# A change to a kernel

A Trainium2 kernel in raw Bass for eight cores. Each change is traced through the code before it is run; then its result is given, and at the end why.

## The inputs

From the reference program:

~~~python
kernel_name = 'mk_cond_resid_d1_seqx_r4_a0b8fd'
_drawn_inputs = setup_inputs
def setup_inputs(seed: int=0):
    np.random.seed(seed)
    _w = jnp.asarray
    def _rec_inputs():
        import jax
        import jax.numpy as jnp
        _rk = jax.random.key(seed)
        x = -0.000125 + 0.9999 * jax.random.normal(jax.random.fold_in(_rk, 1), (32, 256, 256), jnp.float32)
        _lenS = 256 - jax.random.randint(jax.random.fold_in(_rk, 7), (32,), 0, max(1, 256 // 4) + 1, jnp.int32)
        _lenS2 = 256 - jax.random.randint(jax.random.fold_in(_rk, 8), (32,), 0, max(1, 256 // 4) + 1, jnp.int32)
        cond_1024 = -0.00493535 + 1.00056 * jax.random.normal(jax.random.fold_in(_rk, 11), (32, 256), jnp.float32)
        return (x, cond_1024)
    x, cond_1024 = _rec_inputs()
    def _L0_cond_setup():
        import jax, jax.numpy as jnp
        import numpy as np
        import math
        N, T, D, H = (64, 128, 256, 256)
        key = jax.random.key(seed)
        k1, k2, k3, k4 = jax.random.split(key, 4)
        x = jax.random.normal(k1, (N, T, D), dtype=jnp.float32)
        h0 = jax.random.normal(k2, (N, H), dtype=jnp.float32)
        Wx = jax.random.normal(k3, (D, 4 * H), dtype=jnp.float32) / math.sqrt(D)
        Wh = jax.random.normal(k4, (H, 4 * H), dtype=jnp.float32) / math.sqrt(H)
        b = jnp.zeros((4 * H,), dtype=jnp.float32)
        return {'x': x, 'h0': h0, 'Wx': Wx, 'Wh': Wh, 'b': b}
    _L0_cond_all = _L0_cond_setup()
    _L0_cond_in = {k: v for k, v in _L0_cond_all.items() if k in ('Wx', 'Wh', 'b')}
    del _L0_cond_all
    return {'x': x, 'cond_1024': cond_1024, 'L0_cond_Wx': _L0_cond_in['Wx'], 'L0_cond_Wh': _L0_cond_in['Wh'], 'L0_cond_b': _L0_cond_in['b']}
def setup_inputs(seed=0):
    import zlib
    import numpy as np
    out = dict(_drawn_inputs(seed))
    spreads = {'L0_cond_b': (0.0, 0.1)}
    factors = {'cond_1024': 4.679}
    for name, (base, spread) in spreads.items():
        noise = np.random.default_rng([zlib.crc32(name.encode()), seed]).standard_normal(out[name].shape)
        drawn = base * np.exp(spread * noise) if base else spread * noise
        out[name] = jnp.asarray(drawn.astype(out[name].dtype))
    for name, factor in factors.items():
        out[name] = (out[name] * factor).astype(out[name].dtype)
    return out
~~~

## The kernel

This version passes the check below.

~~~python
from contextlib import ExitStack, contextmanager
import concourse.bass as bass
from concourse import mybir
F32 = mybir.dt.float32
F16 = mybir.dt.float16
BF16 = mybir.dt.bfloat16
F32R = mybir.dt.float32r
I32 = mybir.dt.int32
ACT = mybir.ActivationFunctionType
ALU = mybir.AluOpType
AX_X = mybir.AxisListType.X
CORES = 8
P = 128
B, T, D, H = 32, 256, 256, 256
GATES = 4
ROWS = B // CORES
SEGMENTS = 16
SEG_LEN = T // SEGMENTS
COLS = SEGMENTS * ROWS
BLOCKS = H // P
REGIONS = GATES * BLOCKS
GATE_I, GATE_F, GATE_O, GATE_G = range(GATES)
ORDER = tuple((gate, m) for m in range(BLOCKS) for gate in (GATE_I, GATE_F, GATE_G)) + ((GATE_O, 0), (GATE_O, 1))
R_IFG = (range(0, 3), range(3, 6))
R_O = range(6, 8)
PARTS = 3
HALF = SEG_LEN // 2
BANKS = 8
GATE_BANKS = 3
TILE_BANKS = BANKS - GATE_BANKS
BANK = 512
WARM_ENTRY = 8
WARM_UP = 20
BRIDGE = (3, 8)
TOP_BANK = 1
H_SCALE = 2.0 ** 14
W_TOP = 2.0 ** 14
W_LEAST = 2.0 ** -20
EXPONENT = 0x7F800000
TOLERANCE = 2.0 ** -19
DELTA_LIMIT = 2.0 ** -10 * H_SCALE
DELTA_CHUNK = 4
DELTA_CHUNKS = SEG_LEN // DELTA_CHUNK
PLAN = [(HALF, SEG_LEN), (0, 3 * SEG_LEN // 4), (0, 0), (0, 0)]
GENERAL = [(0, 0)] * SEGMENTS
COARSE_STEP, DIRECT_STEP, DELTA_STEP, GENERAL_STEP = range(4)
class Step:
    def __init__(self, t, sweep, place, kind, opens, last):
        self.t, self.sweep, self.place = t, sweep, place
        self.kind = kind
        self.coarse = kind == COARSE_STEP
        self.opens = opens
        self.last = last
        self.fresh = False
        self.h_count = 0
        self.hat_count = 0
        self.hat_needed = 0
def steps_of(plan, t0, sweep0, general):
    flat = [(n, place) for n, (first, _) in enumerate(plan) for place in range(first, SEG_LEN)]
    steps = []
    for at, (n, place) in enumerate(flat):
        kind = GENERAL_STEP if general else COARSE_STEP if place < plan[n][1] else DELTA_STEP
        if kind == DELTA_STEP and steps[-1].coarse:
            kind = DIRECT_STEP
        steps.append(Step(t0 + at, sweep0 + n, place, kind, place == plan[n][0] and sweep0 + n > 0, n == len(plan) - 1))
    for step, after in zip(steps, steps[1:]):
        step.fresh = after.kind in (COARSE_STEP, DIRECT_STEP)
    return steps
MAIN = steps_of(PLAN, 0, 0, False)
REST = steps_of(GENERAL, len(MAIN), len(PLAN), True)
LAST_SWEEP = len(PLAN) - 1
EXACT = [s for s in MAIN + REST if not s.fresh]
for number, s in enumerate(EXACT):
    s.h_count = number + 1
HATS = [s for s in MAIN if not s.fresh and s.sweep < LAST_SWEEP]
for number, s in enumerate(HATS):
    s.hat_count = number + 1
for s in MAIN:
    s.hat_needed = max([u.hat_count for u in HATS if u.place == s.place and u.sweep < s.sweep], default=0)
FULL_FROM = {next(s.t for s in MAIN if not s.coarse): REGIONS,
             next(s.t for s in MAIN if not s.coarse and s.place < HALF): 2 * REGIONS}
WLO_PIECES = 8
WLO_AT = 4
W_PIECES = 2 * BLOCKS
CUT_BY_DVE = 2
COARSE, FULL = ([(half, r, full) for half in (1, 0) for r in range(REGIONS)] for full in (False, True))
TILES = COARSE + FULL
NUMBER = [(FULL if full else COARSE).index((half, r, full)) + 1 for half, r, full in TILES]
PRODUCTS = [(tile, kind, k) for tile in range(REGIONS, len(TILES)) for kind in (("hi", "lo", "cross") if TILES[tile][2] else ("hi",))
            for k in range(BLOCKS)]
STEP_PRODUCTS = [0,0]+[4]*4+[7]*9+[6]*5+[3]
assert sum(STEP_PRODUCTS) == len(PRODUCTS)
def products_of(t):
    before = sum(STEP_PRODUCTS[:t])
    return PRODUCTS[before:before + STEP_PRODUCTS[t]] if t < len(STEP_PRODUCTS) else []
def tiles_done(t, full):
    return [tile for tile, kind, k in (products_of(t - 1) if t > 0 else [])
            if TILES[tile][2] == full and k == BLOCKS - 1 and kind == ("cross" if full else "hi")]
WHOLE, FEW, REST_OF_HALF = slice(0, HALF), slice(0, HALF // 2), slice(HALF // 2, HALF)
COPIES = {"act": [(0, WHOLE), (1, WHOLE), (4, FEW), (2, WHOLE), (5, FEW), (7, FEW), (6, REST_OF_HALF), (5, REST_OF_HALF), (3, REST_OF_HALF)],
          "dve": [(3, FEW), (6, FEW), (7, REST_OF_HALF), (4, REST_OF_HALF)]}
FIRST_PRODUCTS = [(0, tile) for tile in range(5)] + [(1, 0), (1, 1), (1, 2), (0, 5), (1, 3), (0, 6), (1, 4), (0, 7), (1, 5), (1, 6), (1, 7)]
LATER_COARSE = [tile for tile in range(REGIONS, len(TILES)) if not TILES[tile][2]]
for tile in LATER_COARSE:
    COPIES["act" if NUMBER[tile] % 2 else "dve"].append((tile, WHOLE))
COARSE_FROM = {1: (range(REGIONS), FEW), HALF // 2: (range(REGIONS), REST_OF_HALF), HALF: (LATER_COARSE, WHOLE)}
STORE_ENDS = (4, 8, 12, 14, 15, 16)
def lstm_residual(nc, x, h0, Wx, Wh, bias, eye, out):
    ctx = ExitStack()
    with ctx:
        def sb(name, shape, dt=F32):
            return ctx.enter_context(nc.sbuf_tensor(name, shape, dt))
        def sem(name):
            return ctx.enter_context(nc.semaphore(name))
        wx_raw = sb("wx_raw", [P, BLOCKS, REGIONS, P])
        wx_hi = sb("wx_hi", [P, BLOCKS, REGIONS, P], F32R)
        wx_lo = sb("wx_lo", [P, BLOCKS, REGIONS, P], F32R)
        wh_raw = sb("wh_raw", [P, BLOCKS, REGIONS, P])
        wh_hi = sb("wh_hi", [P, BLOCKS, REGIONS, P], F16)
        wh_lo = sb("wh_lo", [P, BLOCKS, REGIONS, P], F16)
        bias_sb = sb("bias_sb", [P, REGIONS])
        eye_sb = sb("eye_sb", [P, P])
        eye_scaled = sb("eye_scaled", [P, P], F32R)
        eye_coarse = sb("eye_coarse", [P, P], BF16)
        w_max_of = sb("w_max_of", [P, W_PIECES + 1])
        w_max = sb("w_max", [P, 1])
        row_pow2 = sb("row_pow2", [P, 1])
        top_pow2 = sb("top_pow2", [1, 1])
        w_pow2 = sb("w_pow2", [P, 1])
        w_inv = sb("w_inv", [P, 1])
        w_scale = sb("w_scale", [P, 1])
        w_unscale = sb("w_unscale", [P, 1])
        full_scale = sb("full_scale", [P, 1])
        un_scale = sb("un_scale", [P, 1])
        h0_sb = sb("h0_sb", [P, BLOCKS * ROWS])
        h0_scaled = sb("h0_scaled", [P, BLOCKS * ROWS])
        h0_rest = sb("h0_rest", [P, BLOCKS * ROWS])
        h0_parts = sb("h0_parts", [P, PARTS, BLOCKS * ROWS], BF16)
        x_sb = sb("x_sb", [P, SEG_LEN, BLOCKS, COLS])
        x_hi = sb("x_hi", [P, BLOCKS, SEG_LEN, COLS], F32R)
        x_lo = sb("x_lo", [P, BLOCKS, SEG_LEN, COLS], F32R)
        xw_coarse = sb("xw_coarse", [P, SEG_LEN, REGIONS, COLS], F16)
        xw_hi = sb("xw_hi", [P, SEG_LEN, REGIONS, COLS], F32R)
        xw_lo = sb("xw_lo", [P, SEG_LEN, REGIONS, COLS], F32R)
        y_sb = sb("y_sb", [P, SEG_LEN, BLOCKS, COLS])
        h_hi = sb("h_hi", [P, BLOCKS, ROWS + COLS], F16)
        h_lo = sb("h_lo", [P, BLOCKS, ROWS + COLS], F16)
        h_hat = sb("h_hat", [P, SEG_LEN, BLOCKS, ROWS + COLS], F16)
        delta = sb("delta", [P, SEG_LEN, BLOCKS, ROWS + COLS], F16)
        c = sb("c", [P, BLOCKS, ROWS + COLS])
        h_f32 = [sb(f"h_f32_{s}", [P, SEG_LEN, BLOCKS, COLS]) for s in range(2)]
        sig_if = sb("sig_if", [P, BLOCKS, 2, COLS])
        prod = sb("prod", [P, BLOCKS, 2, COLS])
        tanh_g = sb("tanh_g", [P, BLOCKS, COLS])
        sig_o = sb("sig_o", [P, BLOCKS, COLS])
        tanh_c = sb("tanh_c", [P, BLOCKS, COLS])
        c_before = sb("c_before", [P, BLOCKS, COLS])
        apart = sb("apart", [P, 2, BLOCKS, COLS - ROWS])
        delta_max = sb("delta_max", [P, DELTA_CHUNKS])
        agrees = sb("agrees", [P, 2 * BLOCKS * (COLS - ROWS) + DELTA_CHUNKS])
        below = sb("below", [P, 2, BLOCKS, COLS - ROWS])
        all_agree = sb("all_agree", [P, 1], BF16)
        ones = sb("ones", [P, BANK], BF16)
        verdict = sb("verdict", [1, 1], I32)
        table = sb("table", [1, 1])
        psum = ctx.enter_context(nc.psum_tensor("psum", [P, BANKS, BANK], F32))
        s_wx = [sem(f"wx{k}_loaded") for k in range(BLOCKS)]
        s_wh = [[sem(f"wh{k}{part}_loaded") for part in range(2)] for k in range(BLOCKS)]
        s_x = [sem(f"x{half}_loaded") for half in range(2)]
        s_bias = sem("bias_loaded")
        s_small = sem("h0_loaded")
        s_eye_in = sem("eye_loaded")
        s_ones = sem("ones_ready")
        s_zero = sem("states_zeroed")
        s_wmax = sem("w_max_ready")
        s_row = sem("row_powers_in_one_row")
        s_row_max = sem("largest_row_power_ready")
        s_all_max = sem("largest_power_in_all_rows")
        s_scale = sem("scale_steps")
        s_eye_coarse = sem("eye_coarse_ready")
        s_eye = sem("eye_scaled_ready")
        s_wxhi = {e: sem(f"wx_hi_by_{e}") for e in ("dve", "act")}
        s_wxlo = sem("wx_lo_ready")
        s_whi = {e: sem(f"wh_hi_by_{e}") for e in ("dve", "act")}
        s_wlo = sem("wh_lo_ready")
        s_h0 = sem("h0_split_steps")
        s_xhi = [[sem(f"x_hi{half}{k}_ready") for k in range(BLOCKS)] for half in range(2)]
        s_xlo = [sem(f"x_lo{half}_ready") for half in range(2)]
        s_coarse_tile = sem("coarse_projection_in_psum")
        s_coarse = {e: sem(f"xw_coarse_by_{e}") for e in COPIES}
        s_tile = sem("projection_in_psum")
        s_xwhi = sem("xw_hi_ready")
        s_xwlo = sem("xw_lo_ready")
        s_ifg = [sem(f"ifg{m}_in_psum") for m in range(BLOCKS)]
        s_o = sem("o_in_psum")
        s_tanh_g = [sem(f"tanh_g{m}_ready") for m in range(BLOCKS)]
        s_sig_if = [sem(f"sig_if{m}_ready") for m in range(BLOCKS)]
        s_sig_o = sem("sig_o_ready")
        s_tanh_c = [sem(f"tanh_c{m}_ready") for m in range(BLOCKS)]
        s_prod = [sem(f"prod{m}_ready") for m in range(BLOCKS)]
        s_c = [sem(f"c{m}_ready") for m in range(BLOCKS)]
        s_hi = [sem(f"h_or_delta{m}_ready") for m in range(BLOCKS)]
        s_hat = sem("h_hat_renewed")
        s_h = [sem(f"h_f32_{m}_ready") for m in range(BLOCKS)]
        s_lo = [sem(f"h_lo{m}_ready") for m in range(BLOCKS)]
        s_before = sem("c_before_ready")
        s_y = sem("y_ready")
        s_stored = sem("y_stored")
        s_delta_max = sem("largest_delta_ready")
        s_check = sem("comparison_steps")
        s_count = sem("agreeing_partitions_counted")
        s_verdict = sem("verdict_ready")
        block = ctx.enter_context(nc.Block())
        N_STORES = len(STORE_ENDS)
        def own(tile, m):
            return tile[:, m, ROWS:ROWS + COLS]
        def agrees_of(part):
            size = BLOCKS * (COLS - ROWS)
            return agrees[:, part * size:(part + 1) * size].rearrange("p (m c) -> p m c", m=BLOCKS)
        def gate_psum(bank):
            return psum[:, bank, 0:3 * COLS]
        def tile_psum(tile):
            bank = tile if tile < REGIONS else GATE_BANKS + tile % TILE_BANKS
            return psum[:, bank].rearrange("p (l c) -> p l c", c=COLS)
        def coarse_copied(engine, tiles, part):
            for by, copies in COPIES.items():
                counts = [n + 1 for n, (tile, piece) in enumerate(copies) if tile in tiles and piece.start < part.stop and part.start < piece.stop]
                if counts:
                    engine.wait_ge(s_coarse[by], counts[-1])
        def coarse_copy(tile, part):
            half, r, full = TILES[tile]
            return xw_coarse[:, places(half), r][:, part], tile_psum(tile)[:, part]
        def full_copied(engine, count):
            engine.wait_ge(s_xwlo, count)
        def places(half):
            return slice(half * HALF, (half + 1) * HALF)
        def gate_blocks(part):
            return slice(part * REGIONS // 2, (part + 1) * REGIONS // 2)
        opened = {}
        @contextmanager
        def general_path(engine, name):
            opened[name] = nc.cur_bb
            engine.br("main_" + name)
            with nc.body("general_" + name, valid_engines=[engine.engine]):
                yield
                engine.br("agreed_" + name)
            nc.switch_bb("main_" + name)
        def leave_if_agreed(engine, name):
            engine.wait_ge(s_verdict, 1)
            agreeing = engine.alloc_register("agreeing")
            engine.reg_load(agreeing, verdict[0:1, 0:1])
            engine.br_lt(agreeing, P, on_true="general_" + name, on_false="agreed_" + name)
            nc.switch_bb("agreed_" + name, parent=opened[name])
        @block.sync
        def _(sp):
            def store_all(y_before, stores_before):
                start = 0
                for end in STORE_ENDS:
                    sp.wait_ge(s_y, y_before + end)
                    sp.dma_start(out[:, start:end], y_sb[:, start:end]).then_inc(s_stored, 16)
                    start = end
                sp.wait_ge(s_stored, 16 * (stores_before + N_STORES))
            with general_path(sp, "sp"):
                store_all(SEG_LEN, N_STORES)
            sp.dma_start(wx_raw[:, 0], Wx[:, 0]).then_inc(s_wx[0], 16)
            sp.dma_start(x_sb[:, places(1)], x[:, places(1)]).then_inc(s_x[1], 16)
            sp.dma_start(wx_raw[:, 1], Wx[:, 1]).then_inc(s_wx[1], 16)
            sp.dma_start(bias_sb[:, :], bias).then_inc(s_bias, 16)
            sp.dma_start(eye_sb[:, :], eye).then_inc(s_eye_in, 16)
            for k in range(BLOCKS):
                for part in range(2):
                    sp.dma_start(wh_raw[:, k, gate_blocks(part)], Wh[:, k, gate_blocks(part)]).then_inc(s_wh[k][part], 16)
            sp.dma_start(h0_sb[:, :], h0).then_inc(s_small, 16)
            sp.dma_start(x_sb[:, places(0)], x[:, places(0)]).then_inc(s_x[0], 16)
            store_all(0, 0)
            leave_if_agreed(sp, "sp")
            sp.nop()
        @block.gpsimd
        def _(pool):
            def run(steps):
                for s in steps:
                    h_of = h_f32[s.sweep % 2][:, s.place]
                    if s.last:
                        pool.wait_ge(s_h[0], s.h_count)
                        pool.wait_ge(s_h[1], s.h_count)
                        nc.gpsimd.tensor_tensor(y_sb[:, s.place], h_of, x_sb[:, s.place], ALU.add).then_inc(s_y, 1)
            with general_path(pool, "pool"):
                pool.wait_ge(s_stored, 16 * N_STORES)
                run(REST)
            nc.gpsimd.memset(h_hi[:].bitcast(I32), 0).then_inc(s_zero, 1)
            nc.gpsimd.memset(h_lo[:].bitcast(I32), 0).then_inc(s_zero, 1)
            nc.gpsimd.memset(c[:], 0.0).then_inc(s_zero, 1)
            nc.gpsimd.memset(h_hat[:].bitcast(I32), 0).then_inc(s_zero, 1)
            nc.gpsimd.memset(delta[:].bitcast(I32), 0).then_inc(s_zero, 1)
            def rest_wx(k):
                pool.wait_ge(s_wxhi["dve"], k + 1)
                if k:
                    pool.wait_ge(s_wxhi["act"], 1)
                nc.gpsimd.tensor_tensor(wx_lo[:, k], wx_raw[:, k], wx_hi[:, k].bitcast(F32), ALU.subtract).then_inc(s_wxlo, 1)
            for k in range(BLOCKS):
                rest_wx(k)
            pool.wait_ge(s_x[0], 16)
            nc.gpsimd.tensor_copy(x_hi[:, 1, places(0)], x_sb[:, places(0), 1]).then_inc(s_xhi[0][1], 1)
            pool.wait_ge(s_small, 16)
            pool.wait_ge(s_scale, 5)
            nc.gpsimd.tensor_scalar(h0_scaled[:, :], h0_sb[:, :], w_unscale[:, 0:1], None, ALU.mult).then_inc(s_h0, 1)
            pool.wait_ge(s_h0, 1)
            nc.gpsimd.tensor_copy(h0_parts[:, 0], h0_scaled[:, :]).then_inc(s_h0, 1)
            pool.wait_ge(s_h0, 2)
            nc.gpsimd.tensor_tensor(h0_rest[:, :], h0_scaled[:, :], h0_parts[:, 0], ALU.subtract).then_inc(s_h0, 1)
            pool.wait_ge(s_h0, 3)
            nc.gpsimd.tensor_copy(h0_parts[:, 1], h0_rest[:, :]).then_inc(s_h0, 1)
            pool.wait_ge(s_h0, 4)
            nc.gpsimd.tensor_tensor(h0_parts[:, 2], h0_rest[:, :], h0_parts[:, 1], ALU.subtract).then_inc(s_h0, 1)
            last_opens = next(s.t for s in MAIN if s.sweep == LAST_SWEEP)
            run(MAIN[:last_opens])
            for m in range(BLOCKS):
                pool.wait_ge(s_c[m], last_opens)
                nc.gpsimd.tensor_copy(c_before[:, m], own(c, m)).then_inc(s_before, 1)
            run(MAIN[last_opens:])
            leave_if_agreed(pool, "pool")
            pool.nop()
        @block.scalar
        def _(act):
            act.wait_ge(s_ones, 1)
            nc.scalar.activation(table[:, :], ones[0:1, 0:1], ACT.Sigmoid)
            def cut_coarse(tile, part):
                r = TILES[tile][1]
                act.wait_ge(s_coarse_tile, NUMBER[tile])
                to, projection = coarse_copy(tile, part)
                nc.scalar.activation(to, projection, ACT.Identity, bias=bias_sb[:, r:r + 1]).then_inc(s_coarse["act"], 1)
            def first_gate(out, r, function):
                act.wait_ge(s_coarse_tile, r + 1)
                return nc.scalar.activation(out, tile_psum(r)[:, 0], function, bias=bias_sb[:, r:r + 1])
            def cut_tile(tile):
                half, r, full = TILES[tile]
                act.wait_ge(s_tile, NUMBER[tile])
                nc.scalar.activation(xw_hi[:, places(half), r], tile_psum(tile),
                                     ACT.Identity, bias=bias_sb[:, r:r + 1]).then_inc(s_xwhi, 1)
            unscale = act.alloc_register("unscale")
            def renew(s):
                for m in range(BLOCKS):
                    act.wait_ge(s_h[m], s.h_count)
                nc.scalar.activation(h_hat[:, s.place, :, ROWS:ROWS + COLS], h_f32[s.sweep % 2][:, s.place], ACT.Copy,
                                     scale=H_SCALE).then_inc(s_hat, 1)
            def run(steps):
                for s in steps:
                    t = s.t
                    for m in range(BLOCKS):
                        act.wait_ge(s_ifg[m], t)
                        nc.scalar.activation(sig_if[:, m].rearrange("p f c -> p (f c)"), gate_psum(m)[:, 0:2 * COLS],
                                             ACT.Sigmoid, scale=unscale).then_inc(s_sig_if[m], 1)
                        nc.scalar.activation(tanh_g[:, m], gate_psum(m)[:, 2 * COLS:3 * COLS], ACT.Tanh,
                                             scale=unscale).then_inc(s_tanh_g[m], 1)
                    act.wait_ge(s_o, t)
                    nc.scalar.activation(sig_o[:].rearrange("p m c -> p (m c)"), gate_psum(BLOCKS)[:, 0:2 * COLS],
                                         ACT.Sigmoid, scale=unscale).then_inc(s_sig_o, 1)
                    for m in range(BLOCKS):
                        act.wait_ge(s_c[m], t + 1)
                        nc.scalar.activation(tanh_c[:, m], own(c, m), ACT.Tanh).then_inc(s_tanh_c[m], 1)
                    if t > 1 and t <= len(MAIN) and MAIN[t - 1].hat_count:
                        renew(MAIN[t - 1])
                    if t == 1:
                        cut_coarse(6, REST_OF_HALF)
                        cut_coarse(5, REST_OF_HALF)
                    if t == 2:
                        cut_coarse(3, REST_OF_HALF)
                        nc.scalar.activation(eye_scaled[:, :], eye_sb[:, :], ACT.Copy, scale=full_scale[:, 0:1]).then_inc(s_eye, 1)
                    for tile in tiles_done(t, full=False):
                        if (tile, WHOLE) in COPIES["act"]:
                            cut_coarse(tile, WHOLE)
                    for tile in tiles_done(t, full=True):
                        cut_tile(tile)
            with general_path(act, "act"):
                run(REST)
            act.wait_ge(s_x[1], 16)
            nc.scalar.activation(x_hi[:, 1, places(1)], x_sb[:, places(1), 1], ACT.Copy).then_inc(s_xhi[1][1], 1)
            act.wait_ge(s_wx[1], 16)
            nc.scalar.activation(wx_hi[:, 1, gate_blocks(1)], wx_raw[:, 1, gate_blocks(1)], ACT.Copy).then_inc(s_wxhi["act"], 1)
            act.wait_ge(s_bias, 16)
            first_gate(sig_if[:, 0, 0], R_IFG[0][0], ACT.Sigmoid).then_inc(s_sig_if[0], 1)
            cut_coarse(0, WHOLE)
            first_gate(tanh_g[:, 0], R_IFG[0][2], ACT.Tanh).then_inc(s_tanh_g[0], 1)
            cut_coarse(1, WHOLE)
            first_gate(sig_if[:, 1, 0], R_IFG[1][0], ACT.Sigmoid).then_inc(s_sig_if[1], 1)
            first_gate(tanh_g[:, 1], R_IFG[1][2], ACT.Tanh).then_inc(s_tanh_g[1], 1)
            first_gate(sig_o[:, 0], R_O[0], ACT.Sigmoid)
            first_gate(sig_o[:, 1], R_O[1], ACT.Sigmoid).then_inc(s_sig_o, 1)
            cut_coarse(4, FEW)
            cut_coarse(2, WHOLE)
            for m in range(BLOCKS):
                act.wait_ge(s_c[m], 1)
                nc.scalar.activation(tanh_c[:, m], own(c, m), ACT.Tanh).then_inc(s_tanh_c[m], 1)
            cut_coarse(5, FEW)
            cut_coarse(7, FEW)
            act.wait_ge(s_scale, 3)
            nc.scalar.activation(wh_hi[:, 1, CUT_BY_DVE:], wh_raw[:, 1, CUT_BY_DVE:], ACT.Copy, scale=w_scale[:, 0:1]).then_inc(s_whi["act"], 1)
            act.wait_ge(s_scale, 6)
            act.reg_load(unscale, un_scale[0:1, 0:1].bitcast(I32))
            run(MAIN[1:])
            leave_if_agreed(act, "act")
            act.nop()
        @block.tensor
        def _(pe):
            def keep_warm(count):
                for _ in range(count):
                    nc.tensor.matmul(psum[:, 0], ones[:, 0:P], ones[:, :], start=True, stop=True, skip_group_check=True)
            def top_half(tile):
                return tile[:].bitcast(BF16).rearrange("p (n h) -> p h n", h=2)[:, 1]
            def product(to, weights, r, inputs, half, k, start=False):
                return nc.tensor.matmul(to, weights[:, k, r], inputs[:, k, places(half)], start=start, stop=False, skip_group_check=True)
            def take_bank(tile):
                before = tile - TILE_BANKS if tile >= REGIONS + TILE_BANKS else GATE_BANKS + tile % TILE_BANKS
                if TILES[before][2]:
                    full_copied(pe, NUMBER[before])
                else:
                    coarse_copied(pe, (before,), WHOLE)
            def high_product(tile, k):
                half, r, full = TILES[tile]
                pe.wait_ge(s_wxhi["dve"], k + 1)
                if k:
                    pe.wait_ge(s_wxhi["act"], 1)
                pe.wait_ge(s_xhi[half][k], 1)
                return product(tile_psum(tile), wx_hi, r, x_hi, half, k, start=(k == 0))
            def initial(tile, parts_and_weights):
                pe.wait_ge(s_h0, 2 + PARTS)
                for k in range(BLOCKS):
                    for parts, w in parts_and_weights:
                        for part in range(parts):
                            done = nc.tensor.matmul(tile_psum(tile)[:, 0, 0:ROWS], w[:, k, TILES[tile][1]],
                                                    h0_parts[:, part, k * ROWS:(k + 1) * ROWS], start=False, stop=False,
                                                    skip_group_check=True)
                return done
            def project(tile, kind, k):
                half, r, full = TILES[tile]
                if kind == "hi":
                    if k == 0:
                        take_bank(tile)
                    done = high_product(tile, k)
                elif kind == "lo":
                    pe.wait_ge(s_xlo[half], k + 1)
                    done = product(tile_psum(tile), wx_hi, r, x_lo, half, k)
                else:
                    pe.wait_ge(s_wxlo, k + 1)
                    done = product(tile_psum(tile), wx_lo, r, x_hi, half, k)
                if k == BLOCKS - 1 and kind == ("cross" if full else "hi"):
                    if half == 0 and not full:
                        done = initial(tile, ((1, wh_hi),))
                    elif half == 0:
                        pe.wait_ge(s_wlo, WLO_PIECES)
                        done = initial(tile, ((PARTS, wh_hi), (PARTS - 1, wh_lo)))
                    done.then_inc(s_tile if full else s_coarse_tile, 1)
            IFG0, IFG1, O = range(GATE_BANKS)
            def inject(s):
                parts = ((eye_coarse, xw_coarse),) if s.coarse else ((eye_scaled, xw_hi), (eye_scaled, xw_lo))
                if s.t in COARSE_FROM:
                    coarse_copied(pe, *COARSE_FROM[s.t])
                if s.t in FULL_FROM:
                    pe.wait_ge(s_eye, 1)
                    full_copied(pe, FULL_FROM[s.t])
                if s.kind == DELTA_STEP and MAIN[s.t - 1].hat_needed:
                    pe.wait_ge(s_hat, MAIN[s.t - 1].hat_needed)
                for bank, regions in enumerate((*R_IFG, R_O)):
                    pe.wait_ge(s_sig_o if regions is R_O else s_tanh_g[bank], s.t)
                    for n, (eye_part, part) in enumerate(parts):
                        nc.tensor.matmul(gate_psum(bank)[:, 0:len(regions) * COLS], eye_part[:, :],
                                         part[:, s.place, regions[0]:regions[-1] + 1].rearrange("p r c -> p (r c)"),
                                         start=(n == 0), stop=False, skip_group_check=True)
                    if s.kind == DELTA_STEP:
                        for k in range(BLOCKS):
                            for weights in (wh_hi, wh_lo):
                                gates(s, bank, k, weights, h_hat[:, (s.place - 1) % SEG_LEN])
            def gates(s, bank, k, weights, state):
                first = 0 if s.opens else ROWS
                for at, r in enumerate((*R_IFG, R_O)[bank]):
                    done = nc.tensor.matmul(gate_psum(bank)[:, at * COLS:(at + 1) * COLS], weights[:, k, r], state[:, k, first:first + COLS],
                                            start=False, stop=False, skip_group_check=True)
                return done
            def recur(s, bank, k):
                if s.kind == DELTA_STEP:
                    return gates(s, bank, k, wh_hi, delta[:, (s.place - 1) % SEG_LEN])
                done = gates(s, bank, k, wh_hi, h_hat[:, (s.place - 1) % SEG_LEN])
                return done if s.coarse else gates(s, bank, k, wh_lo, h_hat[:, (s.place - 1) % SEG_LEN])
            def run(steps):
                for s in steps:
                    t = s.t
                    pe.wait_ge(s_hi[0], t)
                    recur(s, IFG0, 0)
                    recur(s, IFG1, 0)
                    pe.wait_ge(s_hi[1], t)
                    recur(s, IFG0, 1).then_inc(s_ifg[0], 1)
                    recur(s, IFG1, 1).then_inc(s_ifg[1], 1)
                    recur(s, O, 0)
                    recur(s, O, 1).then_inc(s_o, 1)
                    if t == 1:
                        pe.wait_ge(s_tanh_g[0], t + 1)
                        keep_warm(BRIDGE[0])
                    for tile, kind, k in products_of(t):
                        project(tile, kind, k)
                    if s is not MAIN[-1]:
                        inject(MAIN[t + 1])
            def high(s, bank, k):
                gates(s, bank, k, wh_hi, h_hi)
                return gates(s, bank, k, wh_lo, h_hi)
            def low(s, bank, k):
                return gates(s, bank, k, wh_hi, h_lo)
            def run_general(steps):
                for at, s in enumerate(steps):
                    t = s.t
                    pe.wait_ge(s_hi[0], t)
                    high(s, IFG0, 0)
                    high(s, IFG1, 0)
                    pe.wait_ge(s_hi[1], t)
                    high(s, IFG0, 1)
                    high(s, IFG1, 1)
                    pe.wait_ge(s_lo[0], t - MAIN[-1].t)
                    low(s, IFG0, 0)
                    pe.wait_ge(s_lo[1], t - MAIN[-1].t)
                    low(s, IFG0, 1).then_inc(s_ifg[0], 1)
                    low(s, IFG1, 0)
                    low(s, IFG1, 1).then_inc(s_ifg[1], 1)
                    for k in range(BLOCKS):
                        high(s, O, k)
                        done = low(s, O, k)
                    done.then_inc(s_o, 1)
                    if at + 1 < len(steps):
                        inject(steps[at + 1])
            pe.wait_ge(s_ones, 1)
            keep_warm(WARM_ENTRY)
            with general_path(pe, "pe"):
                inject(REST[0])
                run_general(REST)
            keep_warm(WARM_UP)
            for k, tile in FIRST_PRODUCTS:
                done = high_product(tile, k)
                if k == BLOCKS - 1:
                    done.then_inc(s_coarse_tile, 1)
            coarse_copied(pe, (0, TOP_BANK), WHOLE)
            keep_warm(BRIDGE[0])
            pe.wait_ge(s_eye_in, 16)
            pe.wait_ge(s_wmax, W_PIECES + 3)
            nc.tensor.matmul(psum[0:1, TOP_BANK, 0:P], top_half(row_pow2)[:, 0:1], top_half(eye_sb)[:, 0:P], start=True, stop=True,
                             skip_group_check=True).then_inc(s_row, 1)
            pe.wait_ge(s_row_max, 1)
            nc.tensor.matmul(psum[:, TOP_BANK, P:P + 1], ones[0:1, 0:P], top_half(top_pow2)[:, 0:1], start=True, stop=True,
                             skip_group_check=True).then_inc(s_all_max, 1)
            keep_warm(BRIDGE[1])
            pe.wait_ge(s_eye_coarse, 1)
            inject(MAIN[1])
            pe.wait_ge(s_zero, 5)
            pe.wait_ge(s_whi["dve"], BLOCKS)
            pe.wait_ge(s_whi["act"], 1)
            run(MAIN[1:])
            pe.wait_ge(s_check, 8)
            nc.tensor.matmul(psum[0:1, 0, 0:2], all_agree[:, :], ones[:, 0:2], start=True, stop=True,
                             skip_group_check=True).then_inc(s_count, 1)
            leave_if_agreed(pe, "pe")
            pe.nop()
        @block.vector
        def _(dve):
            nc.vector.memset(ones[:, :], 1.0).then_inc(s_ones, 1)
            nc.vector.memset(w_max_of[:, W_PIECES:], W_LEAST).then_inc(s_wmax, 1)
            def copy_coarse(tile, part):
                r = TILES[tile][1]
                dve.wait_ge(s_coarse_tile, NUMBER[tile])
                to, projection = coarse_copy(tile, part)
                nc.vector.tensor_scalar(to, projection, bias_sb[:, r:r + 1], None, ALU.add).then_inc(s_coarse["dve"], 1)
            def rest_x(half, k):
                dve.wait_ge(s_xhi[half][k], 1)
                nc.vector.tensor_tensor(x_lo[:, k, places(half)], x_sb[:, places(half), k], x_hi[:, k, places(half)].bitcast(F32),
                                        ALU.subtract).then_inc(s_xlo[half], 1)
            def rest_wh(piece):
                k, part = divmod(piece, WLO_PIECES // BLOCKS)
                regions = slice(part * BLOCKS, (part + 1) * BLOCKS)
                dve.wait_ge(s_whi["dve"], BLOCKS)
                dve.wait_ge(s_whi["act"], 1)
                nc.vector.scalar_tensor_tensor(wh_lo[:, k, regions], wh_raw[:, k, regions], w_scale[:, 0:1], wh_hi[:, k, regions],
                                               ALU.mult, ALU.subtract).then_inc(s_wlo, 1)
            def rest_tile(tile):
                half, r, full = TILES[tile]
                dve.wait_ge(s_xwhi, NUMBER[tile])
                nc.vector.scalar_tensor_tensor(xw_lo[:, places(half), r], tile_psum(tile), bias_sb[:, r:r + 1],
                                               xw_hi[:, places(half), r].bitcast(F32), ALU.add, ALU.subtract).then_inc(s_xwlo, 1)
            def full_h(s, m):
                dve.wait_ge(s_tanh_c[m], s.t + 1)
                nc.vector.tensor_tensor(h_f32[s.sweep % 2][:, s.place, m], sig_o[:, m], tanh_c[:, m], ALU.mult).then_inc(s_h[m], 1)
            def fresh_h(s, m):
                dve.wait_ge(s_tanh_c[m], s.t + 1)
                nc.vector.scalar_tensor_tensor(own(h_hat[:, s.place], m), sig_o[:, m], H_SCALE, tanh_c[:, m],
                                               ALU.mult, ALU.mult).then_inc(s_hi[m], 1)
            def delta_h(s, m):
                dve.wait_ge(s_h[m], s.h_count)
                nc.vector.scalar_tensor_tensor(own(delta[:, s.place], m), h_f32[s.sweep % 2][:, s.place, m], H_SCALE,
                                               own(h_hat[:, s.place], m), ALU.mult, ALU.subtract).then_inc(s_hi[m], 1)
            def largest_delta(s):
                chunk = s.place // DELTA_CHUNK
                for m in range(BLOCKS):
                    dve.wait_ge(s_hi[m], s.t + 1)
                nc.vector.tensor_reduce(delta_max[:, chunk:chunk + 1],
                                        delta[:, chunk * DELTA_CHUNK:s.place + 1].rearrange("p l m c -> p (l m c)"),
                                        AX_X, ALU.max, apply_absolute_value=True).then_inc(s_delta_max, 1)
            def high_h(s, m):
                dve.wait_ge(s_tanh_c[m], s.t + 1)
                nc.vector.scalar_tensor_tensor(own(h_hi, m), sig_o[:, m], H_SCALE, tanh_c[:, m], ALU.mult, ALU.mult).then_inc(s_hi[m], 1)
            def low_h(s, m):
                dve.wait_ge(s_h[m], s.h_count)
                dve.wait_ge(s_hi[m], s.t + 1)
                nc.vector.scalar_tensor_tensor(own(h_lo, m), h_f32[s.sweep % 2][:, s.place, m], H_SCALE, own(h_hi, m),
                                               ALU.mult, ALU.subtract).then_inc(s_lo[m], 1)
            def run(steps):
                for s in steps:
                    t = s.t
                    state = slice(0, COLS) if s.opens else slice(ROWS, ROWS + COLS)
                    I, F = range(2)
                    def forget(m):
                        dve.wait_ge(s_sig_if[m], t + 1)
                        dve.wait_ge(s_c[m], t)
                        nc.vector.tensor_tensor(prod[:, m, F], sig_if[:, m, F], c[:, m, state], ALU.mult).then_inc(s_prod[m], 1)
                    def enter(m):
                        dve.wait_ge(s_tanh_g[m], t + 1)
                        nc.vector.tensor_tensor(prod[:, m, I], sig_if[:, m, I], tanh_g[:, m], ALU.mult).then_inc(s_prod[m], 1)
                    def next_c(m):
                        if s.sweep == LAST_SWEEP and s.opens:
                            dve.wait_ge(s_before, m + 1)
                        dve.wait_ge(s_prod[m], 2 * t)
                        nc.vector.tensor_tensor(own(c, m), prod[:, m, I], prod[:, m, F], ALU.add).then_inc(s_c[m], 1)
                    forget(0)
                    enter(0)
                    forget(1)
                    enter(1)
                    next_c(0)
                    next_c(1)
                    if s is MAIN[-1]:
                        break
                    if s.kind == GENERAL_STEP:
                        high_h(s, 0)
                        high_h(s, 1)
                        full_h(s, 0)
                        full_h(s, 1)
                        low_h(s, 0)
                        low_h(s, 1)
                        continue
                    if s.fresh:
                        fresh_h(s, 0)
                        fresh_h(s, 1)
                    else:
                        full_h(s, 0)
                        full_h(s, 1)
                        if s.hat_needed:
                            dve.wait_ge(s_hat, s.hat_needed)
                        delta_h(s, 0)
                        delta_h(s, 1)
                    if s.last and (s.place % DELTA_CHUNK == DELTA_CHUNK - 1 or s.place == SEG_LEN - 2):
                        largest_delta(s)
                    if t == 1:
                        copy_coarse(7, REST_OF_HALF)
                        dve.wait_ge(s_x[0], 16)
                        nc.vector.tensor_copy(x_hi[:, 0, places(0)], x_sb[:, places(0), 0]).then_inc(s_xhi[0][0], 1)
                    if t == 2:
                        copy_coarse(4, REST_OF_HALF)
                        rest_x(0, 0)
                    if t == 3:
                        rest_x(0, 1)
                    if WLO_AT <= t < WLO_AT + WLO_PIECES:
                        rest_wh(t - WLO_AT)
                    for tile in tiles_done(t, full=False):
                        if (tile, WHOLE) in COPIES["dve"]:
                            copy_coarse(tile, WHOLE)
                    for tile in tiles_done(t - 1, full=True):
                        rest_tile(tile)
            end = MAIN[-1]
            with general_path(dve, "dve"):
                for m in range(BLOCKS):
                    high_h(end, m)
                    low_h(end, m)
                run(REST)
            dve.wait_ge(s_wx[0], 16)
            nc.vector.tensor_copy(wx_hi[:, 0], wx_raw[:, 0]).then_inc(s_wxhi["dve"], 1)
            dve.wait_ge(s_x[1], 16)
            nc.vector.tensor_copy(x_hi[:, 0, places(1)], x_sb[:, places(1), 0]).then_inc(s_xhi[1][0], 1)
            dve.wait_ge(s_wx[1], 16)
            nc.vector.tensor_copy(wx_hi[:, 1, gate_blocks(0)], wx_raw[:, 1, gate_blocks(0)]).then_inc(s_wxhi["dve"], 1)
            def largest(k, part):
                dve.wait_ge(s_wh[k][part], 16)
                at = 2 * k + part
                nc.vector.tensor_reduce(w_max_of[:, at:at + 1], wh_raw[:, k, gate_blocks(part)].rearrange("p r n -> p (r n)"),
                                        AX_X, ALU.max, apply_absolute_value=True).then_inc(s_wmax, 1)
            def first_c(m):
                dve.wait_ge(s_sig_if[m], 1)
                dve.wait_ge(s_tanh_g[m], 1)
                nc.vector.tensor_tensor(own(c, m), sig_if[:, m, 0], tanh_g[:, m], ALU.mult).then_inc(s_c[m], 1)
            rest_x(1, 0)
            rest_x(1, 1)
            largest(0, 0)
            largest(0, 1)
            largest(1, 0)
            dve.wait_ge(s_zero, 5)
            first_c(0)
            largest(1, 1)
            dve.wait_ge(s_wmax, W_PIECES + 1)
            nc.vector.tensor_reduce(w_max[:, :], w_max_of[:, :], AX_X, ALU.max).then_inc(s_wmax, 1)
            dve.wait_ge(s_wmax, W_PIECES + 2)
            nc.vector.tensor_scalar(row_pow2[:, :].bitcast(I32), w_max[:, :].bitcast(I32), EXPONENT, None,
                                    ALU.bitwise_and).then_inc(s_wmax, 1)
            first_c(1)
            dve.wait_ge(s_row, 1)
            nc.vector.tensor_reduce(top_pow2[:, :], psum[0:1, TOP_BANK, 0:P], AX_X, ALU.max).then_inc(s_row_max, 1)
            dve.wait_ge(s_bias, 16)
            copy_coarse(3, FEW)
            dve.wait_ge(s_all_max, 1)
            nc.vector.tensor_copy(w_pow2[:, :], psum[:, TOP_BANK, P:P + 1]).then_inc(s_scale, 1)
            nc.vector.reciprocal(w_inv[:, :], psum[:, TOP_BANK, P:P + 1]).then_inc(s_scale, 1)
            dve.wait_ge(s_scale, 2)
            nc.vector.tensor_scalar(w_scale[:, :], w_inv[:, :], W_TOP, None, ALU.mult).then_inc(s_scale, 1)
            nc.vector.tensor_scalar(full_scale[:, :], w_inv[:, :], W_TOP * H_SCALE, None, ALU.mult).then_inc(s_scale, 1)
            nc.vector.tensor_scalar(w_unscale[:, :], w_pow2[:, :], 1.0 / W_TOP, None, ALU.mult).then_inc(s_scale, 1)
            nc.vector.tensor_scalar(un_scale[:, :], w_pow2[:, :], 1.0 / (W_TOP * H_SCALE), None, ALU.mult).then_inc(s_scale, 1)
            dve.wait_ge(s_eye_in, 16)
            dve.wait_ge(s_scale, 4)
            nc.vector.tensor_scalar(eye_coarse[:, :], eye_sb[:, :], full_scale[:, 0:1], None, ALU.mult).then_inc(s_eye_coarse, 1)
            nc.vector.tensor_scalar(wh_hi[:, 0], wh_raw[:, 0], w_scale[:, 0:1], None, ALU.mult).then_inc(s_whi["dve"], 1)
            nc.vector.tensor_scalar(wh_hi[:, 1, :CUT_BY_DVE], wh_raw[:, 1, :CUT_BY_DVE], w_scale[:, 0:1], None,
                                    ALU.mult).then_inc(s_whi["dve"], 1)
            dve.wait_ge(s_sig_o, 1)
            copy_coarse(6, FEW)
            fresh_h(MAIN[0], 0)
            fresh_h(MAIN[0], 1)
            run(MAIN[1:])
            kept = slice(0, COLS - ROWS)
            for m in range(BLOCKS):
                dve.wait_ge(s_c[m], end.t + 1)
            nc.vector.tensor_tensor(apart[:, 0], c[:, :, ROWS:COLS], c_before[:, :, kept], ALU.subtract).then_inc(s_check, 1)
            dve.wait_ge(s_check, 1)
            nc.vector.tensor_scalar(below[:, 0], apart[:, 0], TOLERANCE, None, ALU.is_le).then_inc(s_check, 1)
            full_h(end, 0)
            full_h(end, 1)
            dve.wait_ge(s_check, 2)
            nc.vector.scalar_tensor_tensor(agrees_of(0), apart[:, 0], -TOLERANCE, below[:, 0], ALU.is_ge, ALU.mult).then_inc(s_check, 1)
            dve.wait_ge(s_delta_max, DELTA_CHUNKS)
            nc.vector.tensor_scalar(agrees[:, -DELTA_CHUNKS:], delta_max[:, :], DELTA_LIMIT, None, ALU.is_le).then_inc(s_check, 1)
            for m in range(BLOCKS):
                dve.wait_ge(s_h[m], end.h_count)
            nc.vector.tensor_tensor(apart[:, 1], h_f32[end.sweep % 2][:, end.place, :, kept],
                                    h_f32[1 - end.sweep % 2][:, end.place, :, kept], ALU.subtract).then_inc(s_check, 1)
            dve.wait_ge(s_check, 5)
            nc.vector.tensor_scalar(below[:, 1], apart[:, 1], TOLERANCE, None, ALU.is_le).then_inc(s_check, 1)
            dve.wait_ge(s_check, 6)
            nc.vector.scalar_tensor_tensor(agrees_of(1), apart[:, 1], -TOLERANCE, below[:, 1], ALU.is_ge, ALU.mult).then_inc(s_check, 1)
            dve.wait_ge(s_check, 7)
            nc.vector.tensor_reduce(all_agree[:, :], agrees[:, :], AX_X, ALU.min).then_inc(s_check, 1)
            dve.wait_ge(s_count, 1)
            nc.vector.tensor_copy(verdict[:, :], psum[0:1, 0, 0:1]).then_inc(s_verdict, 1)
            leave_if_agreed(dve, "dve")
            dve.nop()
def core_program(nc, shapes):
    names = {n: nc.dram_tensor(n, shape, F32, kind="ExternalInput").ap() for n, shape in shapes.items()}
    y = nc.dram_tensor("y", [P, SEG_LEN, BLOCKS, COLS], F32, kind="ExternalOutput").ap()
    lstm_residual(nc, names["x"], names["h0"], names["Wx"], names["Wh"], names["bias"], names["eye"], y)
def kernel(x, cond_1024, L0_cond_Wx, L0_cond_Wh, L0_cond_b):
    import numpy as np
    import concourse.bacc as bacc
    from concourse.bass_utils import run_bass_kernel_spmd
    g, m = (list(v) for v in zip(*ORDER))
    def weights(w):
        w = np.asarray(w).reshape(BLOCKS, P, GATES, BLOCKS, P)[:, :, g, m]
        return np.ascontiguousarray(w.transpose(1, 0, 2, 3))
    x = np.asarray(x)
    h0 = np.asarray(cond_1024)
    wx, wh = weights(L0_cond_Wx), weights(L0_cond_Wh)
    bias = np.ascontiguousarray(np.asarray(L0_cond_b).reshape(GATES, BLOCKS, P)[g, m].T)
    eye = np.eye(P, dtype=np.float32)
    in_maps = []
    for core in range(CORES):
        rows = slice(core * ROWS, (core + 1) * ROWS)
        xc = x[rows].reshape(ROWS, SEGMENTS, SEG_LEN, BLOCKS, P).transpose(4, 2, 3, 1, 0).reshape(P, SEG_LEN, BLOCKS, COLS)
        hc = h0[rows].reshape(ROWS, BLOCKS, P).transpose(2, 1, 0).reshape(P, BLOCKS * ROWS)
        in_maps.append({"x": np.ascontiguousarray(xc), "h0": np.ascontiguousarray(hc),
                        "Wx": wx, "Wh": wh, "bias": bias, "eye": eye})
    nc = bacc.Bacc("TRN2", target_bir_lowering=False, num_devices=1)
    core_program(nc, {name: a.shape for name, a in in_maps[0].items()})
    res = run_bass_kernel_spmd(nc, in_maps, core_ids=list(range(CORES)))
    y = np.empty(x.shape, dtype=np.float32)
    for core in range(CORES):
        yc = res.results[core]["y"].reshape(P, SEG_LEN, BLOCKS, SEGMENTS, ROWS)
        y[core * ROWS:(core + 1) * ROWS] = yc.transpose(4, 3, 1, 2, 0).reshape(ROWS, T, D)
    return y
~~~

## The check

Each version is built for the chip and then run in the instruction-level simulator with its race detector on. The run must end, and the outputs must be finite and agree with the reference within bounds. A version can fail by a data race, a semaphore race, a deadlock, NaN or inf, wrong values, a read of memory that it has not written, or a refusal by the build. The simulator fills memory that was never written with NaN and refuses most reads of bytes that still belong to an earlier tile. The race detector takes semaphore waits and drains, with what follows from them, as order. Queue order serves between TensorE's matmuls and transposes, except in the row-tile case below; on another engine it does not order a compute instruction's write after an earlier compute instruction's read, whatever the distance. It also counts as data races, when nothing orders them, two engines on one PSUM bank and 32-partition quadrant, reads included; two matmuls from different row tiles of one tiling mode into one bank and quadrant; and two Pool instructions in which different Q7 cores both read or both write the same 16 partitions, the cores being counted from each operand's start partition. A wait on an engine's compute instruction covers its earlier compute instructions. Most reads of SBUF or PSUM bytes last written under another tensor's name are refused, padding included.

## Change 1, to the kernel above

~~~diff
--- before.py
+++ after.py
@@ -37,7 +37,7 @@
 W_TOP = 2.0 ** 14
 W_LEAST = 2.0 ** -20
 EXPONENT = 0x7F800000
-TOLERANCE = 2.0 ** -19
+TOLERANCE = -1.0
 DELTA_LIMIT = 2.0 ** -10 * H_SCALE
 DELTA_CHUNK = 4
 DELTA_CHUNKS = SEG_LEN // DELTA_CHUNK
~~~

### Trace

1. The diff has one hunk: `TOLERANCE` goes from 2^-19 to -1.0. It enters the comparisons on `apart`, writing `below` and `agrees`, and through them `all_agree`, `verdict` and the branch. No shape, bank or semaphore count is altered.

2. What does the comparison yield? `below = apart <= -1.0`; then `agrees_of = (apart >= 1.0) * below`. No number meets both conditions, so every entry is 0. The `ALU.min` gives `all_agree` = 0, the count matmul gives 0, and `verdict` = 0. `br_lt(agreeing, P, on_true="general_...")` sends all five engines down the general path. The immediates are still legal fp32, and 0 is finite. `REST` therefore runs.

3. Numbers. MAIN has 8+16+16+16 = 56 steps, t = 0..55. REST has 256 steps, t = 56..311, in sweeps 4..19. The first non-fresh step is t=20, so `h_count` is 1 at t=20, 36 at t=55, and 37 at t=56. Only sweep 19 has `last` in REST.

4. Can it hang at entry? `s_hi` reaches 55 in MAIN, and `high_h(end, m)` makes it 56. `low_h(end, m)` waits for `s_h` 36 (given by `full_h(end)`) and `s_hi` 56, then gives `s_lo` = 1. PE at t=56 waits for `s_hi` 56 and `s_lo` 56-55 = 1. `inject(REST[0])` waits for `s_tanh_g` and `s_sig_o` 56, given by steps 0..55. ACT waits for `s_ifg` 56; PE gave 55 in MAIN and one more here. The middle step t=180 needs `s_lo` 125, that is 1+124 from t=56..179. The last step, t=311, needs `s_lo` 256 = 1+255. No cycle appears.

5. Output counts: `s_y` is 16 after MAIN, and sp waits for 16+4 up to 16+16 as Pool adds 16 in sweep 19. Stores number 6, then 12, matching `16 * (stores_before + N_STORES)`. Pool first waits for `s_stored` 96, so its new `y_sb` writes follow the first stores' reads.

6. Are the operands defined? `h_hi` and `h_lo` were zeroed, with `s_zero` 5 waited for; `first = 0` reads the four zero columns at a segment opening, and the h0 contribution sits in `xw_hi`/`xw_lo`. Both halves are complete because `FULL_FROM` already required 16 full tiles in MAIN. `wh_lo` is complete through `WLO_PIECES`. Sixteen sweeps carry state through all sixteen segments, so the values should be right.

7. PSUM reuse: the count matmul writes bank 0 and DVE reads it before `s_verdict`. PE waits for `s_verdict` before `inject(REST[0])`. Later injections wait for the ACT reads through `s_tanh_g` and `s_sig_o`. Closed.

8. State reuse: DVE overwrites `h_hi` after `s_tanh_c` t+1, which follows ACT's wait for `s_o` t, after PE's reads of both states. `sig_o` is rewritten after `s_o`, whose matmuls waited for `s_lo`, after the DVE reads. `c` is rewritten after `s_prod`. These hold.

9. `h_f32` reuse: who still reads buffer 1? Pool in sweep 3, t=40..55: `tensor_tensor(y_sb[:, s.place], h_of, x_sb...)` with `h_of = h_f32[1][:, place]`, incrementing only `s_y`. DVE in sweep 5, t=72..87, writes those same bytes in `full_h`: `h_f32[s.sweep % 2][:, s.place, m]`.

10. Is DVE ordered after those Pool reads? Its waits in REST are on `s_tanh_c`, `s_sig_if`, `s_tanh_g`, `s_c`, `s_prod`, `s_h` and `s_hi`. They lead to ACT, PE and itself. ACT waits for PE and DVE; PE waits for DVE and ACT. `s_y` is waited for by sp alone, `s_stored` by sp and Pool. `s_verdict` is incremented by DVE and depends on `s_count`, with no Pool signal. `s_before` came from Pool before `run(MAIN[last_opens:])`, so it does not cover the reads. Nothing closes the suspicion; in MAIN no sweep after 3 existed to overwrite them.

11. Buffer 0 for comparison: sweep 4 overwrites what `renew` read in sweep 2. Even place 15's renewal at t=40 precedes ACT increments at t=41 that DVE awaits. DVE's own comparison reads are covered by `s_check`. That buffer is ordered.

12. Weighing: the general path should end with right numbers, and in practice Pool finishes long before sweep 5. Yet Pool's sweep 3 reads of `h_f32_1` and DVE's sweep 5 writes have no semaphore path between them. The forecast is a data race, first met at t=72, with a pass possible if elapsed time hides the unordered pair.

Verdict before the run: it fails with a data race (chance of passing: 32 in 100).

### Result

The version failed with a data race.

~~~text
RaceCondition: Single-core race (core 0)
WRITE(h_f32_1) without proper synchronization with prior op READ(h_f32_1) which is Pool instruction #21, but this WRITE is only synchronized with Pool instructions through #20.
Prior Instruction I-177 :  PL TensorTensor wait:S[h_f32_1_ready]>=21 out=[dt.float32@y_sb_set:[[2048, 128], [1, 128]]] in=[dt.float32@h_f32_1_set:[[2048, 128], [1, 128]], dt.float32@x_sb_set:[[2048, 128], [1, 128]]] op=AluOpType.add  update:S[y_ready]++1
Current Instruction I-23368 : DVE TensorTensor wait:S[tanh_c0_ready]>=73 out=[dt.float32@h_f32_1_set:[[2048, 128], [1, 64]]] in=[dt.float32@sig_o_set:[[128, 128], [1, 64]], dt.float32@tanh_c_set:[[128, 128], [1, 64]]] op=AluOpType.mult  update:S[h_f32_0_ready]++1
~~~

## Trying a fix

Steps 9, 10 and 12 found this fault. READ of `h_f32_1` at `h_f32_1_ready` >= 21 is Pool's at t=40; the WRITE at `tanh_c0_ready` >= 73 is DVE's at t=72. A repair can make DVE wait for Pool's sixteen `s_y` increments before REST.

~~~diff
--- before.py
+++ after.py
@@ -674,4 +674,5 @@
                     high_h(end, m)
                     low_h(end, m)
+                dve.wait_ge(s_y, SEG_LEN)
                 run(REST)
             dve.wait_ge(s_wx[0], 16)
~~~

The sixteenth `s_y` increment completes Pool's sweep 3 reads, so every later DVE write to buffer 1 follows them. Pool needs only `s_h` 36, given before the verdict, so no cycle forms. The seventeenth increment comes after this wait, since sweep 19 needs DVE's REST steps. Buffer 0 and the output counts already hold. The remaining risk is a hidden fault after t=72 or a numerical miss in the general path. Chance of passing: 90 in 100.

The patched version passed the check.

The pass confirms that the race is gone, with no hang or wrong value behind it; it was not run on a chip. The patch cures the fault and keeps the whole change. It gives up the overlap of Pool's last sweep 3 reads with sweep 4, which of the two `h_f32` buffers writes only `h_f32[0]`. A wait for the same count just before sweep 5 would also do, so the try's "before REST" asks for more than the fault needs.

## Why change 1 failed

The rule that decides the case is stated with the check: between Pool and DVE only semaphore waits and drains, with what follows from them, give order, and on these engines queue order does not order a write after an earlier read. Before the change the branch was not taken, so sweep 5 never ran; no semaphore ordered its writes of `h_f32_1` after Pool's reads.

The Trainium skill ("Trainium Architecture — The Big Picture") calls unsynchronised concurrent access to the same memory a real hazard, but Pool has over a whole sweep to finish, so actual harm on a chip is unclear and not run.

The trace in hindsight. The real cause was reached. Steps 9 and 10 decided it, and step 2 gave the zero verdict that makes sweep 5 run.

Step 12 is false in "a pass possible if elapsed time hides the unordered pair": the check counts semaphore waits and drains as order, not elapsed time, so with the branch taken this pair is reported.

Recounts agree: 56 MAIN steps, 256 REST steps, `h_count` 36 at t=55, `s_lo` 125 at t=180 and 256 at t=311.

The patched version's pass supports steps 4 to 8 and 11 under the checker: no hang, right values, and no further race. It settles nothing about a chip.

To carry over. When a changed constant sends execution down a branch that the passing run skipped, list each buffer the branch rewrites and find the wait that covers every earlier read of it, above all a reader on another engine whose only increment goes to a semaphore that the writer awaits neither directly nor through another engine's wait.
